# A change to a kernel

A Trainium2 kernel in raw Bass. Each change is traced through the code before it is run; then its result is given, and at the end why.

## The inputs

From the reference program:

~~~python
kernel_name = 'mk_cond_resid_d2_seqx_r4_64bf8c'
~~~

The reference program's inputs, by name, type and shape:

~~~text
x: float32 [16, 256, 512]
cond_2048: float32 [16, 512]
L0_cond_W_emb: float32 [512, 1024]
L0_cond_b_emb: float32 [1024]
L0_cond_g_norm: float32 [512]
L0_cond_W_qkv: float32 [512, 1536]
L0_cond_g_q: float32 [32]
L0_cond_g_k: float32 [32]
L0_cond_W_out: float32 [512, 512]
L1_cond_W_ih: float32 [512, 1536]
L1_cond_W_hh: float32 [512, 1536]
L1_cond_b_ih: float32 [1536]
L1_cond_b_hh: float32 [1536]
~~~

## The kernel

This version passes the check below. Parts that the changes do not touch are left out, as marked.

~~~python
from contextlib import ExitStack
import concourse.bass as bass
from concourse import mybir
F32 = mybir.dt.float32
F32R = mybir.dt.float32r
BF16 = mybir.dt.bfloat16
ALU = mybir.AluOpType
ACT = mybir.ActivationFunctionType
AXX = mybir.AxisListType.X
NB = 16
T = 256
D = 512
NH = 16
DH = 32
KC = 4
ST = 8
NT = T // ST
EPS = 1e-6
ADDR = 16512
class Sem:
    def __init__(self, handle):
        self.h = handle
        self.n = 0
    def up(self, k):
        self.n += k
        return (self, self.n)
class Queues:
    def __init__(self):
        self.q = {}
    def put(self, engine, fn, waits, sem, k):
        tok = sem.up(k) if sem is not None else None
        self.q.setdefault(engine, []).append((list(waits), fn, sem, k))
        return tok
    def emit(self, engine, eng):
        reached = {}
        for waits, fn, sem, k in self.q.get(engine, []):
            for tok in waits:
                if tok is None:
                    continue
# ... lines 40 to 43 left out
            ins = fn(eng)
            if sem is not None:
                ins.then_inc(sem.h, k)
def cond_resid_kernel(nc, x, cond, W_emb, b_emb, g_norm, W_qkv, g_q, g_k, W_out, W_ih, W_hh, b_ih, b_hh, out):
    gscr = nc.dram_tensor("gscr", [NT, 128, 4, 3, 128], F32, kind="Internal").ap()
    xscr = nc.dram_tensor("xscr", [T, NB, D], F32, kind="Internal").ap()
    with ExitStack() as ctx:
        def sem(name):
            return Sem(ctx.enter_context(nc.semaphore(name)))
        Q = Queues()
        def pe(fn, *waits, inc=None):
            return Q.put("pe", fn, waits, inc, 1)
        def dve(fn, *waits, inc=None):
            return Q.put("dve", fn, waits, inc, 1)
        def act(fn, *waits, inc=None):
            return Q.put("act", fn, waits, inc, 1)
        before = [None]
        def pool(fn, *waits, inc):
            before[0] = Q.put("pool", fn, [before[0], *waits], inc, 1)
            return before[0]
        def dma(dst, src, *waits, inc):
            return Q.put("sp", lambda e: e.dma_start(dst, src), waits, inc, 16)
        arena = ctx.enter_context(nc.sbuf_tensor("arena", [128, 207 * 1024 // 4], F32))
        base = [ADDR]
        def sb(name, shape, dt=F32):
            n = 2 if dt == BF16 else 4
            for k in shape[1:]:
                n *= k
            h = nc.alloc_sbuf_tensor_at(name, shape, dt, offset=base[0])
            base[0] += (n + 31) // 32 * 32
            assert base[0] <= ADDR + 207 * 1024, name
            return h[:]
        ident = sb("ident", [128, 128])
        Aff = sb("Aff", [128, KC, NB])
        Shf = sb("Shf", [128, KC, NB])
        condT = sb("condT", [128, KC, NB])
        vT = sb("vT", [128, 14])
        gqs = sb("gqs", [128, 1])
# ... lines 82 to 94 left out
        bsum = sb("bsum", [128, 128], BF16)
        bias = sb("bias", [128, 3 * D])
# ... lines 97 to 99 left out
        a_st = base[0]
        st = [(sb(f"kst{e}", [128, 4, 2, KC, 128], F32R), sb(f"qst{e}", [128, 4, 2, KC, 128], F32R)) for e in range(2)]
        a_kh = base[0]
        kh, kl, qh, ql = (sb(n, [128, 2, KC, 128], F32R) for n in ("kh", "kl", "qh", "ql"))
        a_xf = base[0]
        xf = sb("xf", [128, KC, T])
        a_xh = base[0]
        xh = sb("xh", [128, KC, T], F32R)
        xl = sb("xl", [128, KC, T], F32R)
        a_xb = base[0]
        xb = sb("xb", [128, 2, D])
        raw = sb("raw", [128, 2, D])
        wout = sb("wout", [128, KC, D])
        oT = sb("oT", [128, 2, KC, T])
        xres = sb("xres", [128, 2, D])
        x1s = sb("x1s", [128, 2, D])
        V = sb("V", [128, 2, 2, D])
        sq = sb("sq", [128, 2, D])
        P = sb("P", [128, 2, 4, T])
        PT = sb("PT", [128, 4, 2, 128])
        base[0] = a_st
        wemb = sb("wemb", [128, KC, 2 * D])
        wstage = sb("wstage", [128, KC, 3 * D])
        cnat = sb("cnat", [NB, D])
        vnat = sb("vnat", [14, 128])
        assert base[0] <= a_kh
        base[0] = a_w
        whh = sb("whh", [128, KC, 3 * D])
        wih = sb("wih", [128, KC, 3 * D])
        assert base[0] <= a_st
        GI = sb("GI", [128, 2, ST, 4, 128])
        assert base[0] <= a_st + 2 * 16384
        base[0] = a_kh
        nat = sb("nat", [128, 2, 3 * D])
        x1T = sb("x1T", [128, 2, KC, 128])
        assert base[0] <= a_xf
        x1n = sb("x1n", [128, 2, D])
        assert base[0] <= a_xh
        outG = sb("outG", [128, 2, ST, 128])
        assert base[0] <= a_xb
        hG = sb("hG", [128, 2, 128])
        hT = sb("hT", [128, 128])
        bhn = sb("bhn", [128, 128])
        v_r, v_u, v_v, v_w, v_n, v_z, v_d = (sb(f"v{k}", [128, 128]) for k in range(7))
        assert base[0] <= a_xb + 8192
        bhh = outG.rearrange("p e s f -> p (e s f)")[:, 0:3 * D]
        ps = ctx.enter_context(nc.psum_tensor("ps", [128, 8, 512], F32))
        pS = [ps[:, 2 * e:2 * e + 2, :].rearrange("p a (j t) -> p (a j) t", t=T) for e in range(2)]
        pP = ps[:, 4:6, :].rearrange("p a (j k t) -> p (a j) k t", j=2, k=2)
        pO = [ps[:, 6, 128 * e:128 * e + 128] for e in range(2)]
        pR = [ps[:, 6, 256 + 128 * e:384 + 128 * e] for e in range(2)]
        pM = ps[:, 7, :]
        (s_lc, s_lwe, s_lw, s_lwo, s_x, s_xr, s_id, s_cT, s_cTs, s_ss, s_aff, s_ws, s_wi, s_ssx, s_rx, s_xs, s_xT, s_xn,
         s_xh, s_xlo, s_qkv, s_raw, s_sq, s_red, s_rq, s_nrm, s_qT, s_qTs, s_kTs, s_kst, s_qst, s_v, s_S, s_mx, s_ex, s_ri,
         s_rb, s_P, s_pa, s_pd, s_rT, s_pv, s_o, s_op, s_x1) = (
            sem(n) for n in ("s_lc s_lwe s_lw s_lwo s_x s_xr s_id s_cT s_cTs s_ss s_aff s_ws s_wi s_ssx s_rx s_xs s_xT s_xn "
# ... lines 156 to 158 left out
        xtok = {}
        def x_load(b):
            xtok["x"] = dma(xb, x[b].rearrange("(i p) d -> p i d", p=128), xtok.get("xT"), inc=s_x)
        x_load(0)
        dma(cnat, cond, inc=s_lc)
        dma(vnat[0:8, :], b_emb.rearrange("(c p) -> c p", p=128), inc=s_lc)
        dma(vnat[8:12, :], g_norm.rearrange("(c p) -> c p", p=128), inc=s_lc)
        for j in range(4):
            dma(vnat[12:13, 32 * j:32 * j + 32], g_q.rearrange("(o p) -> o p", o=1), inc=s_lc)
            t_cs = dma(vnat[13:14, 32 * j:32 * j + 32], g_k.rearrange("(o p) -> o p", o=1), inc=s_lc)
        t_we = dma(wemb, W_emb.rearrange("(c p) n -> p c n", p=128), inc=s_lwe)
        t_wl = [dma(wstage[:, :, g * D:(g + 1) * D], W_qkv[:, g * D:(g + 1) * D].rearrange("(c p) n -> p c n", p=128), inc=s)
                for g, s in ((1, s_lw), (0, sem("s_lw0")), (2, sem("s_lw2")))]
        t_wo = dma(wout, W_out.rearrange("(c p) n -> p c n", p=128), inc=s_lwo)
        t_id0 = pool(lambda e: e.memset(ident, 0.0), inc=s_id)
        t_id = pool(lambda e: e.affine_select(out=ident, in_=ident, compare_op=ALU.not_equal, fill=1.0,
                                              base=0, pattern=[[-1, 128]], channel_multiplier=1), t_id0, inc=s_id)
        t_mh = pool(lambda e: e.memset(mh, -0.5), inc=s_id)
        def x_square(b):
            for i in range(2):
                r = sqn[0] % 2
                sqn[0] += 1
                xtok["ssx"] = act(lambda e, i=i, r=r: e.activation(sq[:, r, :], xb[:, i, :], ACT.Square,
                                                                   accum_out=ssx[:, i:i + 1]),
                                  xtok["x"], sqfree.get(r), xtok.get("rx"), inc=s_ssx)
                sqfree[r] = xtok["ssx"]
            t = pool(lambda e: e.tensor_scalar(msx, ssx, 1.0 / D, EPS, ALU.mult, ALU.add),
                     xtok["ssx"], xtok.get("rx"), inc=s_rx)
            xtok["rx"] = pool(lambda e: e.tensor_tensor(rx, msx, mh[:, 0:2], ALU.pow),
                              t, t_mh, xtok.get("xs"), inc=s_rx)
        def x_scale(b):
            for i in range(2):
                xtok["xs"] = dve(lambda e, i=i: e.tensor_scalar(xb[:, i, :], xb[:, i, :], rx[:, i:i + 1], None, ALU.mult),
                                 xtok["rx"], inc=s_xs)
        misc = {"free": []}
        def x_transpose(b, half):
            v = pM.rearrange("p (c t) -> p c t", c=2)
            waits = [xtok["xs"], t_id, *misc["free"]]
            for k in range(2):
                for i in range(2):
                    c = 2 * half + k
                    last = k == 1 and i == 1
                    tok = pe(lambda e, k=k, i=i, c=c: e.transpose(v[:, k, 128 * i:128 * i + 128],
                                                                  xb[:, i, 128 * c:128 * c + 128], ident),
                             *waits, inc=s_xT if last else None)
            if half:
                xtok["xT"] = tok
# ... lines 206 to 217 left out
        sqfree = {}
        rawn = [0]
        rawfree = {}
# ... lines 221 to 223 left out
        stok = {}
        used = {}
        def project(b, i, g):
            waits = [xtok["xn"], t_ws[g], *misc["free"]]
            m = slice(128 * i, 128 * i + 128)
            n = slice(g * D, (g + 1) * D)
            for c in range(KC):
                for k, (xp, wp) in enumerate(((xh, wqh), (xl, wqh), (xh, wql))):
                    tok = pe(lambda e, c=c, k=k, xp=xp, wp=wp: e.matmul(pM, xp[:, c, m], wp[:, c, n],
                                                                        start=(c == 0 and k == 0),
                                                                        stop=(c == KC - 1 and k == 2)),
                             *waits, inc=s_qkv if (c, k) == (KC - 1, 2) else None)
            xtok["qkv"] = tok
            if g == 2:
# ... lines 238 to 257 left out
        def normalize(b, i, g):
            r, t1, t5 = gtok[(b, i, g)]
            rv = raw[:, r, :].rearrange("p (h d) -> p h d", d=DH)
            t6 = dve(lambda e: e.tensor_tensor(rv, rv, rq[:, r, :].unsqueeze(2).to_broadcast([128, NH, DH]), ALU.mult),
                     t1, t5, inc=s_nrm)
            redfree[("n", r)] = t6
            gtok[(b, i, g)] = (r, t6)
        def turn(b, i, g):
            r, t6 = gtok.pop((b, i, g))
            v = pM.rearrange("p (c t) -> p c t", c=KC)
            waits = [t6, t_id, *misc["free"]]
            for c in range(KC):
                tok = pe(lambda e, c=c: e.transpose(v[:, c, :], raw[:, r, 128 * c:128 * c + 128], ident),
                         *waits, inc=s_qT if c == KC - 1 else None)
            rawfree[r] = tok
            if g == 0:
# ... lines 274 to 282 left out
        def stack(b, g):
            for r in range(4):
                src = ((qh, ql)[r // 2], (kh, kl)[r % 2])[g]
                for j in range(4):
                    t = dma(st[b % 2][1 - g][32 * r:32 * r + 32, j].bitcast(F32), src[32 * j:32 * j + 32].bitcast(F32), gtok[("t", g)],
                            used.get(("S", b - 2)), *t_pre, inc=(s_qst, s_kst)[g])
            stok["qk"[g]] = t
            ready.setdefault(b, []).append(t)
        NU = NB * 8
        at = {}
        def unit(U):
            return U // 8, U % 4, (U % 8) // 4
        def a_scores(U):
            b, c, i = unit(U)
            e2 = U % 2
            kst, qst = st[b % 2]
            for j in range(4):
                tok = pe(lambda e, j=j: e.matmul(pS[e2][:, j, :], qst[:, j, i, c, :], kst[:, j, :, c, :],
                                                 start=True, stop=True),
                         *ready[b], at.get(("ex", U - 2)), inc=s_S if j == 3 else None)
            at[("S", U)] = tok
            if U % 8 == 7:
                used[("S", b)] = tok
            at[("mx", U)] = dve(lambda e: e.tensor_reduce(nmx[:, e2, :], pS[e2], AXX, ALU.max, negate=True),
                                tok, at.get(("ex", U - 2)), inc=s_mx)
        def a_exp(U):
            e2 = U % 2
            for j in range(4):
                tok = act(lambda e, j=j: e.activation(P[:, e2, j, :], pS[e2][:, j, :], ACT.Exp, bias=nmx[:, e2, j:j + 1],
                                                      accum_out=rsum[:, e2, j:j + 1]),
                          at[("mx", U)], at.get(("T", U - 2)), at.get(("ri", U - 2)), inc=s_ex if j == 3 else None)
            at[("ex", U)] = tok
            at[("ri", U)] = dve(lambda e: e.reciprocal(rinv[:, e2, :], rsum[:, e2, :]), tok, at.get(("rb", U - 2)), inc=s_ri)
            at[("rb", U)] = dve(lambda e: e.tensor_copy(rB[:, e2, :].rearrange("p (j d) -> p j d", j=4),
                                                        rinv[:, e2, :].unsqueeze(2).to_broadcast([128, 4, DH])),
                                at[("ri", U)], at.get(("rT", U - 2)), inc=s_rb)
        def a_turn(U):
            e2 = U % 2
            for j in range(4):
                for k in range(2):
# ... lines 323 to 330 left out
            at[("pd", U)] = dve(lambda e: e.tensor_copy(PT[:, 2:4, :, :], pP[:, 2:4, :, :]), at[("T", U)],
                                at.get(("pv", U - 1)), inc=s_pd)
            at[("rc", U)] = act(lambda e: e.copy(rTs[:, e2, :], pR[e2]), at[("rT", U)], at.get(("o", U - 2)), inc=s_pa)
        def a_out(U):
            b, c, i = unit(U)
            e2 = U % 2
            for k in range(2):
                for j in range(4):
                    h = 4 * c + j
                    tok = pe(lambda e, j=j, k=k, h=h: e.matmul(pO[e2][32 * j:32 * j + 32, :],
                                                               V[:, b % 2, k, 32 * h:32 * h + 32], PT[:, j, k, :],
                                                               start=(k == 0), stop=(k == 1)),
                             at[("rc", U)], at[("pd", U)], at.get(("o", U - 1)),
                             inc=s_pv if (j, k) == (3, 1) else None)
            at[("pv", U)] = tok
            if U % 8 == 7:
                used[("pv", b)] = tok
            at[("o", U)] = dve(lambda e: e.tensor_tensor(oT[:, b % 2, c, 128 * i:128 * i + 128], pO[e2], rTs[:, e2, :],
                                                         ALU.mult),
                               tok, at[("rc", U)], used.get(("op", b - 2, i)), inc=s_o)
        def r_load(b):
            xtok["r"] = dma(xres, x[b].rearrange("(i p) d -> p i d", p=128), used.get(("x1", b - 1)), inc=s_xr)
        def out_proj(b, i):
            waits = [at[("o", 8 * b + 4 * i + 3)], t_wi, *misc["free"]]
            for c in range(KC):
                tok = pe(lambda e, c=c: e.matmul(pM, oT[:, b % 2, c, 128 * i:128 * i + 128], wout[:, c, :],
                                                 start=(c == 0), stop=(c == KC - 1)),
                         *waits, inc=s_op if c == KC - 1 else None)
            used[("op", b, i)] = tok
            t = dve(lambda e: e.tensor_tensor(x1s[:, i, :], pM, xres[:, i, :], ALU.add), tok, xtok["r"],
                    used.get(("xo", i)), inc=s_x1)
            misc["free"] = [t]
            if i:
                used[("x1", b)] = t
            used[("xo", i)] = dma(xscr[128 * i:128 * i + 128, b, :], x1s[:, i, :], t, inc=s_xo[i])
# ... lines 366 to 424 left out
        def slots(b):
            n, m = b + 1, b + 2
            s = {k: [] for k in range(16)}
            def place(k, f, *a):
                s[k].append(lambda: f(*a))
            if m < NB:
# ... lines 431 to 443 left out
            place(3, r_load, b)
            place(11, out_proj, b, 0)
            if m < NB:
                place(6, x_square, m)
                place(10, x_scale, m)
                place(12, x_transpose, m, 0)
                place(14, x_transpose, m, 1)
            if m == NB:
                place(13, b_load)
            if n == NB:
                place(1, b_clear)
                place(8, b_prepare)
                place(12, first_turn)
                for g in range(3):
                    place(13 + g, first_gate, g)
            return s
        (s_bl, s_bb, s_bz, s_b0, s_bn, s_bias, s_lwh, s_lwi, s_1T, s_1c, s_g, s_gb, s_rn, s_z, s_tr, s_u, s_w, s_n, s_d,
         s_tz, s_h, s_hc, s_og) = (
            sem(n) for n in ("s_bl s_bb s_bz s_b0 s_bn s_bias s_lwh s_lwi s_1T s_1c s_g s_gb s_rn s_z s_tr s_u s_w s_n s_d "
                             "s_tz s_h s_hc s_og").split())
        s_xl, s_st, s_gl, s_out = ([sem(f"{n}{e}") for e in range(2)] for n in ("s_xl", "s_st", "s_gl", "s_out"))
        bt = {}
        t_P = []
        F = [ps[:, 3, :], ps[:, 4, :], ps[:, 5, :]]
        ffree = {}
        gn = [0]
        x_v = xscr.rearrange("(t s) b d -> t (s b) d", s=ST)
        def t_xo(tt):
            i = tt // (NT // 2)
            return (s_xo[i], s_xo[i].n)
        def load_x1(tt):
            bt[("xl", tt)] = dma(x1n[:, tt % 2, :], x_v[tt], t_xo(tt), *bt["E"], bt.get(("1T", tt - 2)), inc=s_xl[tt % 2])
        def f_turn(tt, bank=F[2], free=()):
            v = bank.rearrange("p (c t) -> p c t", c=KC)
            for c in range(KC):
                tok = pe(lambda e, c=c: e.transpose(v[:, c, :], x1n[:, tt % 2, 128 * c:128 * c + 128], ident),
                         bt[("xl", tt)], bt.get(("1c", tt - 1)), *(free or t_P), inc=s_1T if c == KC - 1 else None)
            bt[("1T", tt)] = tok
            bt[("1c", tt)] = act(lambda e: e.copy(x1T[:, tt % 2, :, :], v), tok, bt.get(("gi", tt - 2)), inc=s_1c)
            if 2 <= tt + 2 < NT:
                load_x1(tt + 2)
        def f_gate(tt, g, h, c):
            if (h, c) == (0, 0):
                bt["gb"] = gn[0] % 2
                gn[0] += 1
            k = bt["gb"]
            last = (h, c) == (1, KC - 1)
            n = slice(256 * h, 256 * h + 256)
            tok = pe(lambda e: e.matmul(F[k][:, n], x1T[:, tt % 2, c, :], wih[:, c, g * D + 256 * h:g * D + 256 * h + 256],
                                        start=(c == 0), stop=(c == KC - 1)),
                     bt[("1c", tt)], bt["wi"], *ffree.get(k, t_P), inc=s_g if last else None)
            if last:
                ffree[k] = [store_gate(tt, g, F[k], tok)]
        def store_gate(tt, g, bank, tok):
            t = dve(lambda e: e.tensor_tensor(nat[:, tt % 2, g * D:(g + 1) * D], bank, bias[:, g * D:(g + 1) * D], ALU.add),
                    tok, bt["bias"], bt.get(("st", tt - 2)), inc=s_gb)
            bt[("st", tt)] = dma(gscr[tt, :, :, g, :], nat[:, tt % 2, g * D:(g + 1) * D].rearrange("p (j f) -> p j f", j=4),
                                 t, inc=s_st[tt % 2])
            if g == 2:
                bt[("gi", tt)] = tok
                if ("used", tt - 2) in bt or tt < 2:
                    load_g(tt)
            return t
        def first_turn():
            load_x1(0)
            load_x1(1)
            f_turn(0, pM, misc["free"])
            misc["free"] = [bt[("1c", 0)]]
        def first_gate(g):
            waits = [bt[("1c", 0)], bt["wi"], *misc["free"]]
            for c in range(KC):
                tok = pe(lambda e, c=c: e.matmul(pM, x1T[:, 0, c, :], wih[:, c, g * D:(g + 1) * D],
                                                 start=(c == 0), stop=(c == KC - 1)),
                         *waits, inc=s_g if c == KC - 1 else None)
            misc["free"] = [store_gate(0, g, pM, tok)]
        def load_g(tt):
            v = gscr[tt].rearrange("(s b) j g f -> j b s (g f)", s=ST)
            w = xscr.rearrange("(t s) b (j f) -> t j b s f", s=ST, j=4)
            waits = [bt["gz"], *bt.get(("used", tt - 2), [])]
            for j in range(4):
                dma(GI[32 * j:32 * j + 16, tt % 2, :, 3, :], w[tt, j], t_xo(tt), *waits, inc=s_gl[tt % 2])
            for j in range(4):
                bt[("gl", tt)] = dma(GI[32 * j:32 * j + 16, tt % 2, :, 0:3, :].rearrange("p s g f -> p s (g f)"), v[j],
                                     bt[("st", tt)], *waits, inc=s_gl[tt % 2])
        def b_load():
            t_E = bt["E"] = [stok["k"], stok["q"], xtok["qkv"]]
            dma(bias, b_ih.rearrange("(o n) -> o n", o=1).to_broadcast([128, 3 * D]), inc=s_bl)
            bt["bl"] = dma(bhh, b_hh.rearrange("(o n) -> o n", o=1).to_broadcast([128, 3 * D]), *t_E, inc=s_bl)
            t_bz = pool(lambda e: e.memset(bhn, 0.0), *t_E, inc=s_bz)
            t_hz = pool(lambda e: e.memset(hG, 0.0), inc=s_bz)
            for k in range(3):
                bt["bb"] = dma(bhn[32 * k:32 * k + 4, :], b_hh[2 * D:3 * D].rearrange("(j f) -> j f", j=4), t_bz, inc=s_bb)
            for j in range(4):
                bt["h0"] = dma(hG[32 * j:32 * j + 16, 1, :], cond[:, 128 * j:128 * j + 128], t_hz, inc=s_b0)
            bt["wi"] = dma(wih, W_ih.rearrange("(c p) n -> p c n", p=128), *t_E, inc=s_lwi)
            for j in range(4):
                bt["wh"] = dma(whh[32 * j:32 * j + 32, :, :],
                               W_hh[128 * j:128 * j + 128, :].rearrange("(c f) n -> f c n", c=KC), *t_E, inc=s_lwh)
        def b_clear():
            bt["gz"] = pool(lambda e: e.memset(GI, 0.0), used[("S", NB - 2)], inc=s_bz)
        def b_prepare():
            bt["bias"] = dve(lambda e: e.tensor_tensor(bias[:, 0:2 * D], bias[:, 0:2 * D], bhh[:, 0:2 * D], ALU.add),
                             bt["bl"], inc=s_bias)
            parts = [v_r, v_u, v_v]
            rest = [bhn, v_w, v_n]
            t = bt["bb"]
            for k in range(3):
                pk = parts[k].bitcast(BF16)[:, 0:128]
                t = dve(lambda e, k=k, pk=pk: e.tensor_copy(pk, rest[k]), t, inc=s_bn)
                if k < 2:
                    t = dve(lambda e, k=k, pk=pk: e.tensor_tensor(rest[k + 1], rest[k], pk, ALU.subtract), t, inc=s_bn)
            t = dve(lambda e: e.memset(bsum, 0.0), t, inc=s_bn)
            t2 = dve(lambda e: e.memset(selb, 0.0), t, inc=s_bn)
            for k in range(3):
                pk = parts[k].bitcast(BF16)[:, 0:128]
                q = slice(32 * k, 32 * k + 32)
                dve(lambda e, q=q, pk=pk: e.tensor_copy(bsum[q, :], pk[q, :]), t2, inc=s_bn)
                bt["bn"] = dve(lambda e, q=q, k=k: e.tensor_copy(selb[q, :].rearrange("p (j m) -> p j m", j=4),
                                                                 ident[q, 32 * k:32 * k + 4].unsqueeze(2)
                                                                 .to_broadcast([32, 4, 32])), t2, inc=s_bn)
            bt[("hc", -1, 0)] = bt[("hc", -1, 1)] = dve(lambda e: e.transpose(hT, hG[:, 1, :]), bt["h0"], inc=s_hc)
            bt[("h", -1)] = bt["h0"]
        a_scores(0)
        a_exp(0)
        for U in range(NU):
            b = U // 8
            s = slots(b)
            u = U % 8
            if U + 1 < NU:
                a_scores(U + 1)
            if U:
# ... lines 575 to 577 left out
            a_turn(U)
            if U + 1 < NU:
                a_exp(U + 1)
            for f in s[2 * u + 1]:
                f()
        a_out(NU - 1)
        out_proj(NB - 1, 1)
        t_P[:] = [at[("ex", NU - 1)], at[("pa", NU - 1)], at[("pd", NU - 1)], at[("o", NU - 1)]]
        def inject(t):
            pe(lambda e: e.matmul(ps[:, 0, 0:128], ident, GI[:, (t // ST) % 2, t % ST, 0, :], start=True, stop=False,
                                  skip_group_check=True),
               bt[("gl", t // ST)], bt.get(("v", t - 1)), *(t_P if t == 0 else []))
            pe(lambda e: e.matmul(ps[:, 1, 0:128], ident, GI[:, (t // ST) % 2, t % ST, 1, :], start=True, stop=False,
                                  skip_group_check=True), bt.get(("tz", t - 1)))
            pe(lambda e: e.matmul(ps[:, 0, 128:256], selb, bsum, start=False, stop=False, skip_group_check=True), bt["bn"])
        whg = whh.rearrange("p c (g n) -> p c g n", g=3)
        p_n = ps[:, 0, 128:256]
        def step(t, fill):
            tt, s = t // ST, t % ST
            e2 = tt % 2
            gi = GI[:, e2, s, :, :]
            hp, hn = hG[:, (t + 1) % 2, :], hG[:, t % 2, :]
            for c in range(KC):
                for j in range(4):
                    t_rn = pe(lambda e, c=c, j=j: e.matmul(ps[32 * j:32 * j + 32, 0, 0:256], hT[:, 32 * c:32 * c + 32],
                                                           whg[:, c, 0:3:2, 128 * j:128 * j + 128],
                                                           start=False, stop=(c == KC - 1), skip_group_check=True),
                              bt[("hc", t - 1, c // 2)], bt["wh"], inc=s_rn if (c, j) == (KC - 1, 3) else None)
            for c in range(KC):
                for j in range(4):
                    t_zz = pe(lambda e, c=c, j=j: e.matmul(ps[32 * j:32 * j + 32, 1, 0:128], hT[:, 32 * c:32 * c + 32],
                                                           whg[:, c, 1, 128 * j:128 * j + 128],
                                                           start=False, stop=(c == KC - 1), skip_group_check=True),
                              inc=s_z if (c, j) == (KC - 1, 3) else None)
            bt[("tr", t)] = act(lambda e: e.activation(v_r, ps[:, 0, 0:128], ACT.Tanh, scale=0.5), t_rn, bt.get(("v", t - 1)),
                                inc=s_tr)
            k2 = [slice(64 * k, 64 * k + 64) for k in range(2)]
            tv, tw, tn, td, te, th = ([None] * 2 for _ in range(6))
            for k, q in enumerate(k2):
                tv[k] = dve(lambda e, q=q: e.scalar_tensor_tensor(out=v_v[:, q], in0=v_r[:, q], scalar=1.0, in1=p_n[:, q],
                                                                  op0=ALU.add, op1=ALU.mult), bt[("tr", t)], inc=s_u)
            bt[("v", t)] = tv[1]
            for k, q in enumerate(k2):
                tw[k] = dve(lambda e, q=q: e.scalar_tensor_tensor(out=v_w[:, q], in0=v_v[:, q], scalar=0.5, in1=gi[:, 2, q],
                                                                  op0=ALU.mult, op1=ALU.add), tv[k], bt.get(("n", t - 1)),
                            inc=s_w)
            for k, q in enumerate(k2):
                tn[k] = act(lambda e, q=q: e.activation(v_n[:, q], v_w[:, q], ACT.Tanh), tw[k], bt.get(("h", t - 1)), inc=s_n)
            bt[("n", t)] = tn[1]
            bt[("tz", t)] = act(lambda e: e.activation(v_z, ps[:, 1, 0:128], ACT.Tanh, scale=0.5), t_zz, bt.get(("h", t - 1)),
                                inc=s_tz)
            for k, q in enumerate(k2):
                td[k] = dve(lambda e, q=q: e.tensor_tensor(v_d[:, q], hp[:, q], v_n[:, q], ALU.subtract), tn[k],
                            bt[("h", t - 1)], inc=s_d)
# ... lines 632 to 634 left out
            for k, q in enumerate(k2):
                th[k] = dve(lambda e, q=q: e.scalar_tensor_tensor(out=hn[:, q], in0=v_d[:, q], scalar=0.5, in1=v_n[:, q],
                                                                  op0=ALU.mult, op1=ALU.add), te[k], bt.get(("og", t - 2)),
                            inc=s_h)
            bt[("h", t)] = th[1]
            if t < T - 1:
                for k, q in enumerate(k2):
                    bt[("hc", t, k)] = dve(lambda e, q=q: e.transpose(hT[:, q], hn[:, q]), th[k], t_zz, inc=s_hc)
            for f in fill:
                f()
            bt[("og", t)] = pool(lambda e: e.tensor_tensor(outG[:, e2, s, :], hn, gi[:, 3, :], ALU.add), bt[("h", t)],
                                 bt[("gl", tt)], bt["bias"], bt.get(("out", tt - 2)), inc=s_og)
            if s == ST - 1:
                o_v = out.rearrange("b (t s) (j f) -> t j b s f", s=ST, j=4)
                for j in range(4):
                    bt[("out", tt)] = dma(o_v[tt, j], outG[32 * j:32 * j + 16, e2, :, :], bt[("og", t)], inc=s_out[e2])
                bt[("used", tt)] = [bt[("og", t)], bt[("h", t)]]
                if ("gi", tt + 2) in bt:
                    load_g(tt + 2)
            if t < T - 1:
                inject(t + 1)
        def pieces(tt):
            p = [lambda g=g, h=h, c=c: f_gate(tt, g, h, c) for g in range(3) for h in range(2) for c in range(KC)]
            return [lambda: (f_turn(tt), p[0]())] + p[1:]
# ... lines 659 to 668 left out
        def _(eng):
            Q.emit("sp", eng)
            for z in (*s_out, *s_st, *s_xo):
                eng.wait_ge(z.h, z.n)
        @block.tensor
        def _(eng):
            Q.emit("pe", eng)
        @block.vector
        def _(eng):
            Q.emit("dve", eng)
        @block.scalar
        def _(eng):
            Q.emit("act", eng)
        @block.gpsimd
        def _(eng):
            Q.emit("pool", eng)
_INS = ['x', 'cond_2048', 'L0_cond_W_emb', 'L0_cond_b_emb', 'L0_cond_g_norm', 'L0_cond_W_qkv', 'L0_cond_g_q',
        'L0_cond_g_k', 'L0_cond_W_out', 'L1_cond_W_ih', 'L1_cond_W_hh', 'L1_cond_b_ih', 'L1_cond_b_hh']
_OUTS = [((16, 256, 512), 'float32')]
def kernel(**inputs):
# ... lines 689 to 694 left out
    for name in _INS:
        a = _np.ascontiguousarray(inputs[name])
        arrays[f"in_{name}_dram"] = a
        args.append(nc.dram_tensor(f"in_{name}_dram", a.shape, _mybir.dt.from_np(a.dtype), kind="ExternalInput").ap())
    for i, (shape, dtype) in enumerate(_OUTS):
        dt = _mybir.dt.from_np(_np.dtype(dtype))
        args.append(nc.dram_tensor(f"out_{i}_dram", shape, dt, kind="ExternalOutput").ap())
# ... lines 702 to 706 left out
~~~

## The check

Each version is built for the chip and then run in the instruction-level simulator with its race detector on. The run must end, and the outputs must be finite and agree with the reference within bounds. A version can fail by a data race, a semaphore race, a deadlock, NaN or inf, wrong values, a read of memory that it has not written, or a refusal by the build. The simulator fills memory that was never written with NaN and refuses most reads of bytes that still belong to an earlier tile. The race detector takes semaphore waits and drains, with what follows from them, as order. Queue order serves between TensorE's matmuls and transposes, except in the row-tile case below; on another engine it does not order a compute instruction's write after an earlier compute instruction's read, whatever the distance. It also counts as data races, when nothing orders them, two engines on one PSUM bank and 32-partition quadrant, reads included; two matmuls from different row tiles of one tiling mode into one bank and quadrant; and two Pool instructions in which different Q7 cores both read or both write the same 16 partitions, the cores being counted from each operand's start partition. A wait on an engine's compute instruction covers its earlier compute instructions. Most reads of SBUF or PSUM bytes last written under another tensor's name are refused, padding included.

## Change 1, to the kernel above

~~~diff
--- before.py
+++ after.py
@@ -45,7 +45,7 @@
             if sem is not None:
                 ins.then_inc(sem.h, k)
 def cond_resid_kernel(nc, x, cond, W_emb, b_emb, g_norm, W_qkv, g_q, g_k, W_out, W_ih, W_hh, b_ih, b_hh, out):
-    gscr = nc.dram_tensor("gscr", [NT, 128, 4, 3, 128], F32, kind="Internal").ap()
+    gscr = nc.dram_tensor("gscr", [NT, 128, 4, 5, 128], F32, kind="Internal").ap()
     xscr = nc.dram_tensor("xscr", [T, NB, D], F32, kind="Internal").ap()
     with ExitStack() as ctx:
         def sem(name):
@@ -74,6 +74,7 @@
             assert base[0] <= ADDR + 207 * 1024, name
             return h[:]
         ident = sb("ident", [128, 128])
+        identr = sb("identr", [128, 128], F32R)
         Aff = sb("Aff", [128, KC, NB])
         Shf = sb("Shf", [128, KC, NB])
         condT = sb("condT", [128, KC, NB])
@@ -109,12 +110,15 @@
         a_xb = base[0]
         xb = sb("xb", [128, 2, D])
         raw = sb("raw", [128, 2, D])
+        a_wo = base[0]
         wout = sb("wout", [128, KC, D])
         oT = sb("oT", [128, 2, KC, T])
         xres = sb("xres", [128, 2, D])
         x1s = sb("x1s", [128, 2, D])
         V = sb("V", [128, 2, 2, D])
+        a_sq = base[0]
         sq = sb("sq", [128, 2, D])
+        a_P = base[0]
         P = sb("P", [128, 2, 4, T])
         PT = sb("PT", [128, 4, 2, 128])
         base[0] = a_st
@@ -123,26 +127,47 @@
         cnat = sb("cnat", [NB, D])
         vnat = sb("vnat", [14, 128])
         assert base[0] <= a_kh
+        base[0] = a_P
+        bhh = sb("bhh", [128, 3 * D])
+        rest = [sb(f"rest{k}", [128, 128]) for k in range(3)]
+        parts = [sb(f"part{k}", [128, 128], BF16) for k in range(3)]
         base[0] = a_w
         whh = sb("whh", [128, KC, 3 * D])
-        wih = sb("wih", [128, KC, 3 * D])
+        wih_h = sb("wih_h", [128, KC, 3 * D], F32R)
         assert base[0] <= a_st
-        GI = sb("GI", [128, 2, ST, 4, 128])
-        assert base[0] <= a_st + 2 * 16384
+        wst = sb("wst", [128, KC, 3 * D])
+        base[0] = a_st
+        wih_l = sb("wih_l", [128, KC, 3 * D], F32R)
+        x1h, x1l = (sb(n, [128, 2, KC, 128], F32R) for n in ("x1h", "x1l"))
+        a_st1 = a_st + 2 * 16384
+        assert base[0] <= a_st1
+        base[0] = a_st1
+        GI1 = sb("GI1", [128, ST, 6, 128], F32R)
+        outG = sb("outG", [128, 2, ST, 128])
+        assert base[0] <= a_kh
         base[0] = a_kh
-        nat = sb("nat", [128, 2, 3 * D])
-        x1T = sb("x1T", [128, 2, KC, 128])
-        assert base[0] <= a_xf
-        x1n = sb("x1n", [128, 2, D])
-        assert base[0] <= a_xh
-        outG = sb("outG", [128, 2, ST, 128])
-        assert base[0] <= a_xb
+        GI0 = sb("GI0", [128, ST, 6, 128], F32R)
+        a_nat = [base[0], a_wo]
+        nat0 = sb("nat0", [128, 5, D])
+        x1n0 = sb("x1n0", [128, D])
+        assert base[0] <= a_wo
+        base[0] = a_wo
+        nat1 = sb("nat1", [128, 5, D])
+        v_r, v_v, v_w, v_n, v_z, v_d = (sb(f"v{k}", [128, 128]) for k in range(6))
+        assert base[0] <= a_wo + 16384
+        nat = [nat0, nat1]
+        base[0] = a_nat[0]
+        natr0 = sb("natr0", [128, 4, D], F32R)
+        base[0] = a_nat[1]
+        natr1 = sb("natr1", [128, 4, D], F32R)
+        natr = [natr0, natr1]
+        GI = [GI0, GI1]
+        base[0] = a_sq
         hG = sb("hG", [128, 2, 128])
         hT = sb("hT", [128, 128])
-        bhn = sb("bhn", [128, 128])
-        v_r, v_u, v_v, v_w, v_n, v_z, v_d = (sb(f"v{k}", [128, 128]) for k in range(7))
-        assert base[0] <= a_xb + 8192
-        bhh = outG.rearrange("p e s f -> p (e s f)")[:, 0:3 * D]
+        x1n1 = sb("x1n1", [128, D])
+        x1n = [x1n0, x1n1]
+        assert base[0] <= a_P
         ps = ctx.enter_context(nc.psum_tensor("ps", [128, 8, 512], F32))
         pS = [ps[:, 2 * e:2 * e + 2, :].rearrange("p a (j t) -> p (a j) t", t=T) for e in range(2)]
         pP = ps[:, 4:6, :].rearrange("p a (j k t) -> p (a j) k t", j=2, k=2)
@@ -173,6 +198,7 @@
         t_id0 = pool(lambda e: e.memset(ident, 0.0), inc=s_id)
         t_id = pool(lambda e: e.affine_select(out=ident, in_=ident, compare_op=ALU.not_equal, fill=1.0,
                                               base=0, pattern=[[-1, 128]], channel_multiplier=1), t_id0, inc=s_id)
+        t_idr = pool(lambda e: e.tensor_copy(identr, ident), t_id, inc=s_id)
         t_mh = pool(lambda e: e.memset(mh, -0.5), inc=s_id)
         def x_square(b):
             for i in range(2):
@@ -310,7 +336,7 @@
             for j in range(4):
                 tok = act(lambda e, j=j: e.activation(P[:, e2, j, :], pS[e2][:, j, :], ACT.Exp, bias=nmx[:, e2, j:j + 1],
                                                       accum_out=rsum[:, e2, j:j + 1]),
-                          at[("mx", U)], at.get(("T", U - 2)), at.get(("ri", U - 2)), inc=s_ex if j == 3 else None)
+                          at[("mx", U)], at.get(("T", U - 2), bt["bn"]), at.get(("ri", U - 2)), inc=s_ex if j == 3 else None)
             at[("ex", U)] = tok
             at[("ri", U)] = dve(lambda e: e.reciprocal(rinv[:, e2, :], rsum[:, e2, :]), tok, at.get(("rb", U - 2)), inc=s_ri)
             at[("rb", U)] = dve(lambda e: e.tensor_copy(rB[:, e2, :].rearrange("p (j d) -> p j d", j=4),
@@ -451,17 +477,21 @@
             if m == NB:
                 place(13, b_load)
             if n == NB:
-                place(1, b_clear)
-                place(8, b_prepare)
+                place(0, b_weights)
+                place(4, b_first)
+                for g in range(3):
+                    place(5 + 2 * g, b_split, g)
                 place(12, first_turn)
                 for g in range(3):
                     place(13 + g, first_gate, g)
             return s
-        (s_bl, s_bb, s_bz, s_b0, s_bn, s_bias, s_lwh, s_lwi, s_1T, s_1c, s_g, s_gb, s_rn, s_z, s_tr, s_u, s_w, s_n, s_d,
+        (s_bl, s_bb, s_bz, s_b0, s_bn, s_bias, s_lwh, s_1T, s_1c, s_g, s_gb, s_gh, s_gx, s_rn, s_z, s_tr, s_u, s_w, s_n, s_d,
          s_tz, s_h, s_hc, s_og) = (
-            sem(n) for n in ("s_bl s_bb s_bz s_b0 s_bn s_bias s_lwh s_lwi s_1T s_1c s_g s_gb s_rn s_z s_tr s_u s_w s_n s_d "
+            sem(n) for n in ("s_bl s_bb s_bz s_b0 s_bn s_bias s_lwh s_1T s_1c s_g s_gb s_gh s_gx s_rn s_z s_tr s_u s_w s_n s_d "
                              "s_tz s_h s_hc s_og").split())
         s_xl, s_st, s_gl, s_out = ([sem(f"{n}{e}") for e in range(2)] for n in ("s_xl", "s_st", "s_gl", "s_out"))
+        s_lwi = [sem(f"s_lwi{g}") for g in range(3)]
+        s_wsp = sem("s_wsp")
         bt = {}
         t_P = []
         F = [ps[:, 3, :], ps[:, 4, :], ps[:, 5, :]]
@@ -472,14 +502,16 @@
             i = tt // (NT // 2)
             return (s_xo[i], s_xo[i].n)
         def load_x1(tt):
-            bt[("xl", tt)] = dma(x1n[:, tt % 2, :], x_v[tt], t_xo(tt), *bt["E"], bt.get(("1T", tt - 2)), inc=s_xl[tt % 2])
+            bt[("xl", tt)] = dma(x1n[tt % 2], x_v[tt], t_xo(tt), *bt["E"], bt.get(("1T", tt - 2)), inc=s_xl[tt % 2])
         def f_turn(tt, bank=F[2], free=()):
             v = bank.rearrange("p (c t) -> p c t", c=KC)
             for c in range(KC):
-                tok = pe(lambda e, c=c: e.transpose(v[:, c, :], x1n[:, tt % 2, 128 * c:128 * c + 128], ident),
+                tok = pe(lambda e, c=c: e.transpose(v[:, c, :], x1n[tt % 2][:, 128 * c:128 * c + 128], ident),
                          bt[("xl", tt)], bt.get(("1c", tt - 1)), *(free or t_P), inc=s_1T if c == KC - 1 else None)
             bt[("1T", tt)] = tok
-            bt[("1c", tt)] = act(lambda e: e.copy(x1T[:, tt % 2, :, :], v), tok, bt.get(("gi", tt - 2)), inc=s_1c)
+            t = act(lambda e: e.copy(x1h[:, tt % 2, :, :], v), tok, bt["wi"], bt.get(("gi", tt - 2)), inc=s_1c)
+            bt[("1c", tt)] = dve(lambda e: e.tensor_tensor(x1l[:, tt % 2, :, :], v, x1h[:, tt % 2, :, :].bitcast(F32),
+                                                           ALU.subtract), t, bt.get(("gi", tt - 2)), inc=s_1c)
             if 2 <= tt + 2 < NT:
                 load_x1(tt + 2)
         def f_gate(tt, g, h, c):
@@ -489,80 +521,103 @@
             k = bt["gb"]
             last = (h, c) == (1, KC - 1)
             n = slice(256 * h, 256 * h + 256)
-            tok = pe(lambda e: e.matmul(F[k][:, n], x1T[:, tt % 2, c, :], wih[:, c, g * D + 256 * h:g * D + 256 * h + 256],
-                                        start=(c == 0), stop=(c == KC - 1)),
-                     bt[("1c", tt)], bt["wi"], *ffree.get(k, t_P), inc=s_g if last else None)
+            for m, (xp, wp) in enumerate(((x1h, wih_h), (x1l, wih_h), (x1h, wih_l))):
+                tok = pe(lambda e, m=m, xp=xp, wp=wp: e.matmul(F[k][:, n], xp[:, tt % 2, c, :],
+                                                               wp[:, c, g * D + 256 * h:g * D + 256 * h + 256],
+                                                               start=(c == 0 and m == 0), stop=(c == KC - 1 and m == 2)),
+                         bt[("1c", tt)], bt["wl"], *ffree.get(k, t_P), inc=s_g if last and m == 2 else None)
             if last:
                 ffree[k] = [store_gate(tt, g, F[k], tok)]
         def store_gate(tt, g, bank, tok):
-            t = dve(lambda e: e.tensor_tensor(nat[:, tt % 2, g * D:(g + 1) * D], bank, bias[:, g * D:(g + 1) * D], ALU.add),
-                    tok, bt["bias"], bt.get(("st", tt - 2)), inc=s_gb)
-            bt[("st", tt)] = dma(gscr[tt, :, :, g, :], nat[:, tt % 2, g * D:(g + 1) * D].rearrange("p (j f) -> p j f", j=4),
-                                 t, inc=s_st[tt % 2])
+            e2 = tt % 2
+            k = 4 if g == 2 else 2 + g
+            t = t1 = dve(lambda e: e.tensor_tensor(nat[e2][:, k, :], bank, bias[:, g * D:(g + 1) * D], ALU.add),
+                         tok, bt["bias"], bt.get(("st", tt - 2)), inc=s_gb)
+            put = [4]
+            if g < 2:
+                t = act(lambda e: e.copy(natr[e2][:, g, :], nat[e2][:, k, :]), t, bt.get(("st", tt - 2)), inc=s_gh)
+                t = pool(lambda e: e.tensor_tensor(natr[e2][:, k, :], nat[e2][:, k, :], natr[e2][:, g, :].bitcast(F32), ALU.subtract),
+                         t, inc=s_gx)
+                put = [g, k]
+            for m in put:
+                bt[("st", tt)] = dma(gscr[tt, :, :, m, :], (nat[e2] if g == 2 else natr[e2].bitcast(F32))[:, m, :].rearrange("p (j f) -> p j f", j=4), t,
+                                     inc=s_st[e2])
             if g == 2:
                 bt[("gi", tt)] = tok
                 if ("used", tt - 2) in bt or tt < 2:
                     load_g(tt)
-            return t
+            return t1
         def first_turn():
             load_x1(0)
             load_x1(1)
             f_turn(0, pM, misc["free"])
             misc["free"] = [bt[("1c", 0)]]
         def first_gate(g):
-            waits = [bt[("1c", 0)], bt["wi"], *misc["free"]]
+            waits = [bt[("1c", 0)], bt["wl"], *misc["free"]]
             for c in range(KC):
-                tok = pe(lambda e, c=c: e.matmul(pM, x1T[:, 0, c, :], wih[:, c, g * D:(g + 1) * D],
-                                                 start=(c == 0), stop=(c == KC - 1)),
-                         *waits, inc=s_g if c == KC - 1 else None)
+                for m, (xp, wp) in enumerate(((x1h, wih_h), (x1l, wih_h), (x1h, wih_l))):
+                    tok = pe(lambda e, c=c, m=m, xp=xp, wp=wp: e.matmul(pM, xp[:, 0, c, :], wp[:, c, g * D:(g + 1) * D],
+                                                                        start=(c == 0 and m == 0),
+                                                                        stop=(c == KC - 1 and m == 2)),
+                             *waits, inc=s_g if (c, m) == (KC - 1, 2) else None)
             misc["free"] = [store_gate(0, g, pM, tok)]
         def load_g(tt):
             v = gscr[tt].rearrange("(s b) j g f -> j b s (g f)", s=ST)
             w = xscr.rearrange("(t s) b (j f) -> t j b s f", s=ST, j=4)
-            waits = [bt["gz"], *bt.get(("used", tt - 2), [])]
+            g = GI[tt % 2].bitcast(F32)
+            waits = [bt[("gz", tt % 2)], *bt.get(("used", tt - 2), [])]
             for j in range(4):
-                dma(GI[32 * j:32 * j + 16, tt % 2, :, 3, :], w[tt, j], t_xo(tt), *waits, inc=s_gl[tt % 2])
+                dma(g[32 * j:32 * j + 16, :, 5, :], w[tt, j], t_xo(tt), *waits, inc=s_gl[tt % 2])
             for j in range(4):
-                bt[("gl", tt)] = dma(GI[32 * j:32 * j + 16, tt % 2, :, 0:3, :].rearrange("p s g f -> p s (g f)"), v[j],
+                bt[("gl", tt)] = dma(g[32 * j:32 * j + 16, :, 0:5, :].rearrange("p s g f -> p s (g f)"), v[j],
                                      bt[("st", tt)], *waits, inc=s_gl[tt % 2])
         def b_load():
-            t_E = bt["E"] = [stok["k"], stok["q"], xtok["qkv"]]
-            dma(bias, b_ih.rearrange("(o n) -> o n", o=1).to_broadcast([128, 3 * D]), inc=s_bl)
-            bt["bl"] = dma(bhh, b_hh.rearrange("(o n) -> o n", o=1).to_broadcast([128, 3 * D]), *t_E, inc=s_bl)
-            t_bz = pool(lambda e: e.memset(bhn, 0.0), *t_E, inc=s_bz)
-            t_hz = pool(lambda e: e.memset(hG, 0.0), inc=s_bz)
-            for k in range(3):
-                bt["bb"] = dma(bhn[32 * k:32 * k + 4, :], b_hh[2 * D:3 * D].rearrange("(j f) -> j f", j=4), t_bz, inc=s_bb)
+            t_E = bt["E"] = [stok["k"], stok["q"], xtok["qkv"], *rawfree.values(), *sqfree.values()]
+            t_hz = pool(lambda e: e.memset(hG, 0.0), *t_E, inc=s_bz)
+            bt[("gz", 0)] = pool(lambda e: e.memset(GI[0].bitcast(F32), 0.0), inc=s_bz)
             for j in range(4):
                 bt["h0"] = dma(hG[32 * j:32 * j + 16, 1, :], cond[:, 128 * j:128 * j + 128], t_hz, inc=s_b0)
-            bt["wi"] = dma(wih, W_ih.rearrange("(c p) n -> p c n", p=128), *t_E, inc=s_lwi)
             for j in range(4):
                 bt["wh"] = dma(whh[32 * j:32 * j + 32, :, :],
                                W_hh[128 * j:128 * j + 128, :].rearrange("(c f) n -> f c n", c=KC), *t_E, inc=s_lwh)
-        def b_clear():
-            bt["gz"] = pool(lambda e: e.memset(GI, 0.0), used[("S", NB - 2)], inc=s_bz)
-        def b_prepare():
+        def b_weights():
+            for g in range(3):
+                n = slice(g * D, (g + 1) * D)
+                bt[("wi", g)] = dma(wst[:, :, n], W_ih[:, n].rearrange("(c p) n -> p c n", p=128), used[("S", NB - 2)],
+                                    inc=s_lwi[g])
+            bt["wi"] = bt[("wi", 2)]
+        def b_split(g):
+            n = slice(g * D, (g + 1) * D)
+            t = act(lambda e: e.copy(wih_h[:, :, n], wst[:, :, n]), bt[("wi", g)], inc=s_wsp)
+            bt["wl"] = dve(lambda e: e.tensor_tensor(wih_l[:, :, n], wst[:, :, n], wih_h[:, :, n].bitcast(F32), ALU.subtract),
+                           t, inc=s_wsp)
+        def b_bias_load():
+            dma(bias, b_ih.rearrange("(o n) -> o n", o=1).to_broadcast([128, 3 * D]), inc=s_bl)
+            bt["bl"] = dma(bhh, b_hh.rearrange("(o n) -> o n", o=1).to_broadcast([128, 3 * D]), inc=s_bl)
+            t_bz = pool(lambda e: e.memset(rest[0], 0.0), inc=s_bz)
+            for k in range(3):
+                bt["bb"] = dma(rest[0][32 * k:32 * k + 4, :], b_hh[2 * D:3 * D].rearrange("(j f) -> j f", j=4), t_bz, inc=s_bb)
+        def b_bias():
             bt["bias"] = dve(lambda e: e.tensor_tensor(bias[:, 0:2 * D], bias[:, 0:2 * D], bhh[:, 0:2 * D], ALU.add),
                              bt["bl"], inc=s_bias)
-            parts = [v_r, v_u, v_v]
-            rest = [bhn, v_w, v_n]
             t = bt["bb"]
             for k in range(3):
-                pk = parts[k].bitcast(BF16)[:, 0:128]
-                t = dve(lambda e, k=k, pk=pk: e.tensor_copy(pk, rest[k]), t, inc=s_bn)
+                t = dve(lambda e, k=k: e.tensor_copy(parts[k], rest[k]), t, inc=s_bn)
                 if k < 2:
-                    t = dve(lambda e, k=k, pk=pk: e.tensor_tensor(rest[k + 1], rest[k], pk, ALU.subtract), t, inc=s_bn)
+                    t = dve(lambda e, k=k: e.tensor_tensor(rest[k + 1], rest[k], parts[k], ALU.subtract), t, inc=s_bn)
             t = dve(lambda e: e.memset(bsum, 0.0), t, inc=s_bn)
             t2 = dve(lambda e: e.memset(selb, 0.0), t, inc=s_bn)
             for k in range(3):
-                pk = parts[k].bitcast(BF16)[:, 0:128]
                 q = slice(32 * k, 32 * k + 32)
-                dve(lambda e, q=q, pk=pk: e.tensor_copy(bsum[q, :], pk[q, :]), t2, inc=s_bn)
+                dve(lambda e, q=q, k=k: e.tensor_copy(bsum[q, :], parts[k][q, :]), t2, inc=s_bn)
                 bt["bn"] = dve(lambda e, q=q, k=k: e.tensor_copy(selb[q, :].rearrange("p (j m) -> p j m", j=4),
                                                                  ident[q, 32 * k:32 * k + 4].unsqueeze(2)
                                                                  .to_broadcast([32, 4, 32])), t2, inc=s_bn)
+        def b_first():
             bt[("hc", -1, 0)] = bt[("hc", -1, 1)] = dve(lambda e: e.transpose(hT, hG[:, 1, :]), bt["h0"], inc=s_hc)
             bt[("h", -1)] = bt["h0"]
+        b_bias_load()
+        b_bias()
         a_scores(0)
         a_exp(0)
         for U in range(NU):
@@ -582,20 +637,24 @@
                 f()
         a_out(NU - 1)
         out_proj(NB - 1, 1)
-        t_P[:] = [at[("ex", NU - 1)], at[("pa", NU - 1)], at[("pd", NU - 1)], at[("o", NU - 1)]]
+        t_P[:] = [at[("ex", NU - 1)], at[("pa", NU - 1)], at[("pd", NU - 1)], at[("o", NU - 1)],
+                  used[("op", NB - 1, 0)], used[("op", NB - 1, 1)], used[("S", NB - 1)], *misc["free"]]
+        bt[("gz", 1)] = pool(lambda e: e.memset(GI[1].bitcast(F32), 0.0), *t_P, inc=s_bz)
         def inject(t):
-            pe(lambda e: e.matmul(ps[:, 0, 0:128], ident, GI[:, (t // ST) % 2, t % ST, 0, :], start=True, stop=False,
-                                  skip_group_check=True),
-               bt[("gl", t // ST)], bt.get(("v", t - 1)), *(t_P if t == 0 else []))
-            pe(lambda e: e.matmul(ps[:, 1, 0:128], ident, GI[:, (t // ST) % 2, t % ST, 1, :], start=True, stop=False,
-                                  skip_group_check=True), bt.get(("tz", t - 1)))
+            for k in range(2):
+                pe(lambda e, k=k: e.matmul(ps[:, 0, 0:128], identr, GI[(t // ST) % 2][:, t % ST, 2 * k, :], start=(k == 0),
+                                           stop=False, skip_group_check=True),
+                   bt[("gl", t // ST)], bt.get(("v", t - 1)), *(t_P if t == 0 else [t_idr]))
             pe(lambda e: e.matmul(ps[:, 0, 128:256], selb, bsum, start=False, stop=False, skip_group_check=True), bt["bn"])
+            for k in range(2):
+                pe(lambda e, k=k: e.matmul(ps[:, 1, 0:128], identr, GI[(t // ST) % 2][:, t % ST, 2 * k + 1, :], start=(k == 0),
+                                           stop=False, skip_group_check=True), bt.get(("tz", t - 1)))
         whg = whh.rearrange("p c (g n) -> p c g n", g=3)
         p_n = ps[:, 0, 128:256]
         def step(t, fill):
             tt, s = t // ST, t % ST
             e2 = tt % 2
-            gi = GI[:, e2, s, :, :]
+            gi = GI[e2].bitcast(F32)[:, s, 4:6, :]
             hp, hn = hG[:, (t + 1) % 2, :], hG[:, t % 2, :]
             for c in range(KC):
                 for j in range(4):
@@ -618,7 +677,7 @@
                                                                   op0=ALU.add, op1=ALU.mult), bt[("tr", t)], inc=s_u)
             bt[("v", t)] = tv[1]
             for k, q in enumerate(k2):
-                tw[k] = dve(lambda e, q=q: e.scalar_tensor_tensor(out=v_w[:, q], in0=v_v[:, q], scalar=0.5, in1=gi[:, 2, q],
+                tw[k] = dve(lambda e, q=q: e.scalar_tensor_tensor(out=v_w[:, q], in0=v_v[:, q], scalar=0.5, in1=gi[:, 0, q],
                                                                   op0=ALU.mult, op1=ALU.add), tv[k], bt.get(("n", t - 1)),
                             inc=s_w)
             for k, q in enumerate(k2):
@@ -642,7 +701,7 @@
                     bt[("hc", t, k)] = dve(lambda e, q=q: e.transpose(hT[:, q], hn[:, q]), th[k], t_zz, inc=s_hc)
             for f in fill:
                 f()
-            bt[("og", t)] = pool(lambda e: e.tensor_tensor(outG[:, e2, s, :], hn, gi[:, 3, :], ALU.add), bt[("h", t)],
+            bt[("og", t)] = pool(lambda e: e.tensor_tensor(outG[:, e2, s, :], hn, gi[:, 1, :], ALU.add), bt[("h", t)],
                                  bt[("gl", tt)], bt["bias"], bt.get(("out", tt - 2)), inc=s_og)
             if s == ST - 1:
                 o_v = out.rearrange("b (t s) (j f) -> t j b s f", s=ST, j=4)
~~~

### Trace

1. Hunks in order.
- `gscr` gets 5 planes; `identr` (F32R) is new, written by Pool with token `t_idr`.
- Layout: `bhh`, `rest`, `parts` at `a_P`; `wih_h` after `whh`; `wst`, then `wih_l`, `x1h`, `x1l` at `a_st`; `GI1`, `outG` at `a_st1`; `GI0`, `nat0`, `x1n0` from `a_kh`; `nat1` and `v_*` at `a_wo`; `natr` aliases `nat`; `hG`, `hT`, `x1n1` at `a_sq`.
- `a_exp`: default wait `bt["bn"]`.
- `slots`: `b_weights`, `b_first`, `b_split` replace `b_clear`, `b_prepare`.
- Semaphores: `s_gh`, `s_gx`, `s_lwi[0..2]`, `s_wsp` are new.
- `f_turn`: an ACT copy and a DVE subtract, both `inc=s_1c`.
- `f_gate`, `first_gate`: three matmuls per chunk.
- `store_gate`: hi/lo split on ACT and Pool, two DMAs for g<2.
- `load_g`, `b_load`, `inject`, `step`: new planes, new memsets, longer `t_E` and `t_P`.
- `b_bias_load`, `b_bias` are traced before `a_scores(0)`.

2. Space, bytes per partition. Each `st` tensor is 4·2·4·128·4 = 16384, so `a_kh` = `a_st`+65536. `wih_l` 24576 + 2·4096 = 32768 meets `a_st1` exactly. `GI1` 24576 + `outG` 8192 = 32768 meets `a_kh` exactly. From `a_kh` to `a_wo`: 16384 + 3·4096 + 4096 + 4096 = 36864; `GI0` 24576 + `nat0` 10240 + `x1n0` 2048 = 36864, equal. `nat1` 10240 + 6·512 = 13312 ≤ 16384, which covers `wout` and `oT[:, 0]`. At `a_sq`: 1024 + 512 + 2048 ≤ 4096. At `a_P`: 6144 + 1536 + 768 = 8448, so `parts[2]` lies on the first 256 bytes of `PT`. The grand total with 512 more bytes cannot be formed, since lines 82 to 99 are left out.

3. `bhh`, `rest`, `parts` under `P` and `PT`. Do the first exps overwrite them early? For U = 0, 1 `at.get(("T", U - 2), bt["bn"])` waits for the last DVE instruction of `b_bias`, which covers the earlier DVE reads. `PT` is written after the transposes of `P`, in partly omitted `a_turn`; the printed `pd` copy waits `at[("T", U)]`. `bt["bn"]` exists because `b_bias()` is traced first. Closed.

4. The `selb` copy reads `ident` and waits only `t2`. Is `ident` written? `t2` follows `bt["bb"]`, which waits `t_bz`. `pool` chains through `before[0]`, so `t_bz` follows `t_id` and `t_idr`. That chain also covers `identr` in `inject(0)`, whose third matmul is not needed: `bt[("gl", 0)]` follows `("gz", 0)`, a later Pool token.

5. `b_split` on `s_wsp`: two engines now increment one semaphore. `Sem.up` hands out counts in trace order. g=0: ACT → 1, DVE waits ≥1 → 2. g=1: ACT → 3, DVE waits ≥3 → 4. g=2: ACT → 5, DVE waits ≥5 → 6. The ACT copy waits only `bt[("wi", g)]`. Is ACT's g=1 copy ordered after DVE's g=0 subtract? No wait names it; order can come only through attention tokens between the slots.

6. Trace order in batch 15 (U = 120 to 127): slot 5 is 2u+1 with u=2, so `b_split(0)` is traced after `a_exp(123)`; `b_split(1)` at slot 7 after `a_exp(124)`; `b_split(2)` at slot 9 after `a_exp(125)`. The DVE queue after subtract 0 holds `mx(124)`, from `a_scores(U + 1)` at the start of U=123. ACT's `a_exp(124)` waits `at[("mx", 124)]`, and a wait on an engine's compute instruction covers its earlier compute instructions. So subtract 0 is complete before the exps of 124 start, and copy 1 is queued behind them. The same holds for g=2 through `mx(125)`. The suspicion of step 5 closes: count 3 can come only from copy 1.

7. `s_1c`, likewise shared. tt=0: ACT → 1, DVE waits ≥1 → 2. tt=1: the transposes wait `("1c", 0)` = 2, the ACT copy waits `tok` → 3, DVE → 4. A strict chain. `bt[("hc", -1)]` and `s_hc` stay DVE only.

8. `wst` over `st[0]`: loads wait `used[("S", 14)]`, the last score matmul reading `st[0]`. It was traced at U=118, before slot 0 of batch 15. `wih_h` over the QKV weights: the copy waits only the load, which follows `S(119)`. That matmul sits on PE after the projections of batch 15, whose placement is in omitted lines of `slots`; `b_load` at slot 13 of batch 14 treats `xtok["qkv"]` as final, so they precede `b_load`, and its weight DMAs, queued on SP before this load, wait that token.

9. `wih_l` over `wst`: same address, same shape, each subtract in place on columns `n`, after the ACT read. Later splits read `wst` columns g+1, still last written as `wst`. `x1h` starts at +24576, outside `wst`, inside `qst0`; `bt["wi"]` orders it after `S(119)`.

10. Names in `store_gate`. For g=0: DVE writes `nat[:, 2]`, ACT reads it and writes `natr[:, 0]`, Pool reads `nat[:, 2]` and `natr[:, 0]`, and writes `natr[:, 2]`. The DMAs read `natr` planes 0 and 2. For g=2 the DMA reads `nat[:, 4]`, outside the 4 planes of `natr`. Each read uses the last writer's name. Reuse at tt+2 waits `("st", tt - 2)`, the total of five DMAs, 80 per use of `s_st[e2]`.

11. Partial counts on `s_st`: `load_g` waits `bt[("st", tt)]` at g=2, the full 80. The next DMAs on that semaphore follow a wait on this same total. Nothing waits on 32 or 64.

12. `nat1` over `wout` and `oT[:, 0]`: the first write (tt=1) follows `f_gate` matmuls waiting `t_P`, which now holds both `op` tokens of batch 15. `v_r` onward lies at +10240, in `oT[:, 0]`, last read for batch 14 and ordered through `inject(0)` with `t_P`. `nat0` covers `xl`, `xb` and half of `raw`; its write follows `xl(0)`, which waits `t_E`.

13. `x1n1` at `a_sq`+1536 and `x1n0` over `raw[:, 1]`: `t_E` now carries `sqfree` and `rawfree`. Other readers of `sq` lie in omitted `project`. `GI0` memset follows `t_hz` by the Pool chain. `GI1` memset waits `used[("S", 15)]`; `outG` is written by Pool later in the chain.

14. `load_g(1)` needs `("gz", 1)`, set before the GRU loop. `load_g(0)` from slot 15 uses `("gz", 0)` from batch 14. Both keys exist.

15. `inject`: planes 0, 2 (r hi, lo) go to bank 0 columns 0:128, the first with `start=True`; the bias matmul finds bits clear at 128:256 and overwrites. Planes 1, 3 go to bank 1. Plane 4 is n, plane 5 the residual, matching `gi[:, 0]`, `gi[:, 1]`. `f_gate` with h=1 restarts the bank only after h=0 has finished.

16. Legality. The Trainium skill (DMA: Bandwidth & Descriptors) states that a float32r destination casts, which SP cannot do; `load_g` writes through `.bitcast(F32)`, so no cast arises. Pool writes F32R into `identr` and `natr` in SBUF only. Whether Pool may output float32r, or a float32r matmul may read DMA-written planes, the Trainium skill does not say; the values are rounded by ACT and Pool before the round trip.

17. Weighing. No fault is established. The riskiest addition is `s_wsp`, incremented by two engines and closed only indirectly by `at[("mx", U)]` in `a_exp`. Next come Pool's float32r writes and the unseen space total. The forecast is a pass, with a semaphore race or build refusal as the remaining risks.

Verdict before the run: it passes the check (chance of passing: 57 in 100).

### Result

The version passed the check.

## Why change 1 passed

A near version read memory that it had not written, or went out of bounds:

~~~text
RuntimeError: Attempt to read data for sbuf tensor nat0_114 (id: 72) accessed memory that's potentially conflicting with
  - natr0_123 (line 72, 
~~~

From that version to this one:

~~~diff
--- before.py
+++ after.py
@@ -537,9 +537,9 @@
             if g < 2:
                 t = act(lambda e: e.copy(natr[e2][:, g, :], nat[e2][:, k, :]), t, bt.get(("st", tt - 2)), inc=s_gh)
-                t = dve(lambda e: e.tensor_tensor(natr[e2][:, k, :], nat[e2][:, k, :], nat[e2][:, g, :], ALU.subtract),
+                t = pool(lambda e: e.tensor_tensor(natr[e2][:, k, :], nat[e2][:, k, :], natr[e2][:, g, :].bitcast(F32), ALU.subtract),
                          t, inc=s_gx)
                 put = [g, k]
             for m in put:
-                bt[("st", tt)] = dma(gscr[tt, :, :, m, :], nat[e2][:, m, :].rearrange("p (j f) -> p j f", j=4), t,
+                bt[("st", tt)] = dma(gscr[tt, :, :, m, :], (nat[e2] if g == 2 else natr[e2].bitcast(F32))[:, m, :].rearrange("p (j f) -> p j f", j=4), t,
                                      inc=s_st[e2])
             if g == 2:
~~~

The most fragile place is the aliasing in `store_gate`: `natr0` and `natr1` (F32R, 4 planes) are allocated on the bytes of `nat0` and `nat1`. The deciding rule comes from the check's statement: most reads of SBUF or PSUM bytes last written under another tensor's name are refused.

For g<2 the ACT copy writes `natr[e2][:, g, :]` and the subtract writes `natr[e2][:, k, :]`. Two expressions read those planes under the writer's name: the operand `natr[e2][:, g, :].bitcast(F32)` and the DMA source `(nat[e2] if g == 2 else natr[e2].bitcast(F32))`. Plane 4 is written and read as `nat` and lies past the 4 planes of `natr`.

The near version read `nat[e2][:, g, :]` in the subtract and `nat[e2][:, m, :]` in the DMA. Its message names a read of `nat0_114` conflicting with `natr0_123`, but no instruction. The subtract at tt=0, g=0 is likely the read: it takes plane 0 right after the ACT copy wrote it as `natr0`, and the DMAs wait for it. The bytes are the same and the wait on `t` orders the read, so this is likely a checker-only refusal; the chip was not run. The move from DVE to Pool is not what the message blames.

The trace in hindsight. The forecast was right. Step 10 decided it, matching each read to its last writer's name. Step 17 ranked `s_wsp` riskiest instead.

Step 4's "whose third matmul is not needed" is false as written, since that matmul is the needed bias one (`selb`, `bsum`); the chain through `("gz", 0)` holds.

Steps 2 and 12 misplace the end of the block at `a_wo`: `wout` and `oT[:, 0]` end at +12288, so of the 13312 bytes the last 1024, `v_z` and `v_d`, lie in `oT[:, 1]`, which batch 15 still reads. The order holds all the same, because `t_P` in `inject(0)` carries both `op` tokens of batch 15. The sums of step 2 recount correctly (32768, 32768, 36864, 13312, 8448).

Steps 3, 8 and 13 rested on left-out lines (`a_turn`, `slots`, `project`), as did "same address" in step 9, because `wst` starts where `wih_h` ends and `a_w` is set in lines left out; step 2 could not form the total.

The result settles, for build and simulator only: the space fits, Pool's float32r writes are accepted, and `s_wsp` and `s_1c`, each incremented by two engines, raised no semaphore race.

To carry over. When a change allocates a second tensor of another dtype on the same SBUF bytes, list per plane the name of the last write, and check that every later read, DMA sources included, uses that name with a bitcast rather than the sibling tensor.
